# A change to a kernel

A Trainium2 kernel in raw Bass. Each change is traced through the code before it is run; then its result is given, and at the end why.

## The inputs

From the reference program:

~~~python
kernel_name = 'mk_seq_preln_d1_jaxref_r8_a2981b'
_drawn_inputs = setup_inputs
def setup_inputs(seed: int=0):
    np.random.seed(seed)
    _w = jnp.asarray
    def _L0_attn_setup():
        import jax, jax.numpy as jnp
        import numpy as np
        D_K, D_MODEL, NUM_HEADS = (64, 128, 16)
        def _xavier(key, shape):
            fan_in, fan_out = (shape[-2], shape[-1])
            limit = float(np.sqrt(6.0 / (fan_in + fan_out)))
            return jax.random.uniform(key, shape, jnp.float32, -limit, limit)
        key = jax.random.key(seed)
        kx, kq, kk, kv, ko = jax.random.split(key, 5)
        x = jax.random.normal(kx, (2, 256, D_MODEL), dtype=jnp.float32)
        w_q = _xavier(kq, (NUM_HEADS, D_MODEL, D_K))
        w_k = _xavier(kk, (NUM_HEADS, D_MODEL, D_K))
        w_v = _xavier(kv, (NUM_HEADS, D_MODEL, D_K))
        w_o = _xavier(ko, (NUM_HEADS * D_K, D_MODEL))
        return {'x': x, 'w_q': w_q, 'w_k': w_k, 'w_v': w_v, 'w_o': w_o}
    _L0_attn_in = _L0_attn_setup()
    def _L0_ffn_setup():
        import math
        import jax, jax.numpy as jnp
        import numpy as np
        B, S, D, F, E = (8, 256, 128, 512, 8)
        CAPACITY_FACTOR = 1.0
        key = jax.random.key(seed)
        k1, k2, k3, k4 = jax.random.split(key, 4)
        x = jax.random.normal(k1, (B, S, D), dtype=jnp.float32)
        Wr = jax.random.normal(k2, (D, E), dtype=jnp.float32) * (1.0 / math.sqrt(D))
        W1 = jax.random.normal(k3, (E, D, F), dtype=jnp.float32) * (1.0 / math.sqrt(D))
        W2 = jax.random.normal(k4, (E, F, D), dtype=jnp.float32) * (1.0 / math.sqrt(F))
        return {'x': x, 'Wr': Wr, 'W1': W1, 'W2': W2}
    _L0_ffn_in = _L0_ffn_setup()
    _d = {'L0_attn_x': _L0_attn_in['x'], 'L0_attn_w_q': _L0_attn_in['w_q'], 'L0_attn_w_k': _L0_attn_in['w_k'], 'L0_attn_w_v': _L0_attn_in['w_v'], 'L0_attn_w_o': _L0_attn_in['w_o'], 'L0_ffn_Wr': _L0_ffn_in['Wr'], 'L0_ffn_W1': _L0_ffn_in['W1'], 'L0_ffn_W2': _L0_ffn_in['W2']}
    _x0 = _d['L0_attn_x']
    _d['L0_attn_x'] = jax.random.normal(jax.random.fold_in(jax.random.key(seed), 1), (4, 1024, 128), dtype=_x0.dtype)
    del _x0
    return _d
def setup_inputs(seed=0):
    import zlib
    import numpy as np
    out = dict(_drawn_inputs(seed))
    spreads = {}
    factors = {}
    for name, (base, spread) in spreads.items():
        noise = np.random.default_rng([zlib.crc32(name.encode()), seed]).standard_normal(out[name].shape)
        drawn = base * np.exp(spread * noise) if base else spread * noise
        out[name] = jnp.asarray(drawn.astype(out[name].dtype))
    for name, factor in factors.items():
        out[name] = (out[name] * factor).astype(out[name].dtype)
    return out
~~~

## The kernel

This version passes the check below. Parts that the changes do not touch are left out, as marked.

~~~python
from contextlib import ExitStack
import concourse.bass as bass
from concourse import mybir
F32 = mybir.dt.float32
F32R = mybir.dt.float32r
I32 = mybir.dt.int32
U32 = mybir.dt.uint32
BF16 = mybir.dt.bfloat16
ALU = mybir.AluOpType
ACT = mybir.ActivationFunctionType
AX_X = mybir.AxisListType.X
P = 128
HALF = 512
EPS = 1e-5
OCTS = 4
def block_kernel(nc, x_in, w_q, w_k, w_v, w_o, w_r, w_1, w_2, out):
    B, S, D = x_in.shape
    H, _, DK = w_q.shape
    E, _, F = w_1.shape
    T = B * S
    TT = T // P
    QT = S // P
    KT = S // P
    HT = HALF // P
    PAIRS = B * H // 2
    HALVES = 2 * PAIRS
    HP = H // 2
    CAP = -(-T // E)
    FC = F // P
    ST = CAP // P
# ... lines 31 to 35 left out
    out_t = out.rearrange("b (n p) d -> b p n d", p=P)
# ... lines 37 to 40 left out
    W = 2 * D + 2
    slots_d = nc.dram_tensor("tokens_by_slot", (E * CAP, W), F32, kind="Internal").ap()
    out_rows = out.rearrange("b s d -> (b s) d")
    with ExitStack() as ctx:
        def sb(name, shape, dt=F32):
            return ctx.enter_context(nc.sbuf_tensor(name, shape, dt))
        def sem(name):
            return ctx.enter_context(nc.semaphore(name))
        x2 = sb("x2", [P, TT * D])
# ... lines 50 to 53 left out
        moments = sb("moments", [P, 2 * B, QT, 2])
        moment_parts = sb("moment_parts", [P, QT, 6])
        roots = sb("roots", [P, 2 * B, 3, QT])
# ... lines 57 to 82 left out
        wo = [sb(f"wo{i}", [P, D]) for i in range(2)]
# ... lines 84 to 87 left out
        acc = [sb(f"acc{i}", [P, S]) for i in range(2)]
        zr = [sb(f"zr{i}", [P, HALF]) for i in range(2)]
        zT = [sb(f"zT{i}", [P, HALF]) for i in range(2)]
        sums = sb("sums", [P, HALF])
        mxw = [sb(f"mxw{i}", [P, 2 * HT]) for i in range(2)]
        mxt = [sb(f"mxt{i}", [2 * HT, P], F32R) for i in range(2)]
        ones = sb("ones", [P, DK])
        XE = min(E, KT * S // (ST * W))
# ... lines 96 to 98 left out
        def P_tile(kt, p):
            at = (2 * kt + p) * HALF
            return ring[:, at:at + HALF]
        def P_both(kt):
            return ring[:, kt * S:(kt + 1) * S]
        ps_w = ctx.enter_context(nc.psum_tensor("ps_w", [P, 2 * S], F32))
        ps_m = [ctx.enter_context(nc.psum_tensor(f"ps_m{i}", [P, S], F32)) for i in range(2)]
        ps_s = [ps_w[:, i * HALF:(i + 1) * HALF] for i in range(3)]
        ps_z = ps_w[:, 3 * HALF:4 * HALF]
        ps_v = [[m[:, :] for m in ps_m], [ps_w[:, 0:S], ps_w[:, S:2 * S]]]
        lent_qk, lent_turn = ps_m[1][:, 0:HALF], ps_m[1][:, HALF:S]
        lent_out, lent_max = ps_m[0][:, 0:HALF], ps_m[0][:, HALF:S]
# ... lines 111 to 124 left out
        moments_ready = sem("moments_ready")
        root_ready = sem("root_ready")
# ... lines 127 to 152 left out
        sums_done = sem("sums_done")
        sums_copied = sem("sums_copied")
        z_copied = sem("z_copied")
        recip_done = sem("recip_done")
# ... lines 157 to 162 stand in the diff
        w1_loaded = sem("w1_loaded")
        w2_loaded = sem("w2_loaded")
        h2_ready = sem("h2_ready")
        sum_copied = sem("sum_copied")
# ... lines 167 to 175 left out
        index_ready = sem("index_ready")
        scattered = [sem(f"scattered{b}") for b in range(B)]
        residual_stored = sem("residual_stored")
        xe_loaded = [sem(f"xe_loaded{i}") for i in range(XE)]
        xe_turned = sem("xe_turned")
        w1_split = sem("w1_split")
# ... lines 182 to 186 left out
        down_done = sem("down_done")
        ye_ready = sem("ye_ready")
        stored = [sem(f"stored{i}") for i in range(2)]
        def h_tok(b):
            return rows[0][:, :, (b % 2) * D:(b % 2 + 1) * D]
# ... lines 192 to 198 stand in the diff
        first_q = [ps_m[1][:, 0:HALF], ps_s[0]]
# ... lines 200 to 206 stand in the diff
            for j in range(PAIRS):
                pair(j, j % 2, j // HP)
        SPLIT_IN = {0: 0}
        SPLIT_IN.update((HP * b - 2, b) for b in range(1, B))
        def early(j, ahead):
            return j + ahead if 1 <= j + ahead < B else None
        ROUTE_FROM = PAIRS - 9
        assert all(ROUTE_FROM + 2 * b >= HP * (b + 1) + 1 for b in range(1, B - 1)) and ROUTE_FROM + 2 * B <= PAIRS
# ... lines 215 to 221 stand in the diff
        def hot_of(u):
            t = part_of(u)
            return hot_b[:, t.start * E:t.stop * E]
        def steps_of(u, bank):
            nt = ROUTED[u][2]
            return [bank[:, k * QT * E:(k * QT + nt) * E].rearrange("p (t e) -> p t e", e=E) for k in range(3)]
        def known(j, *which):
            return j in which
        @block.sync
        def _(sp):
            for g in range(2):
                sp.dma_start(x2[:, g * HALF:(g + 1) * HALF].rearrange("p (n d) -> p n d", d=D),
                             x_t[0][:, g * HT:(g + 1) * HT, :]).then_inc(x_loaded[0] if g else x_first, 16)
# ... lines 235 to 280 left out
            def place(j, par, use):
# ... lines 282 to 294 left out
                sp.dma_start(keysA[par][p][lo, c].bitcast(F32),
                             qk_rest[s][DK:P, :].bitcast(F32)).then_inc(low_placed[s], 16)
                sp.dma_start(queriesB[par][p][0:DK, c].bitcast(F32),
                             qk_rest[s][0:DK, :].bitcast(F32)).then_inc(low_placed[s], 16)
            def place_max(j, par, h):
                sp.wait_ge(c_copied, 2 * j + h + 1)
                for p in range(2):
                    sp.dma_start(queriesB[par][p][DK:KC, h * HALF:(h + 1) * HALF].bitcast(F32)
                                 .rearrange("o (t q) -> o t q", q=P),
                                 mxt[h][p * HT:(p + 1) * HT, :].bitcast(F32)).then_inc(c_placed, 16)
            def pair(j, par, b):
                nxt = 1 - par
                last = known(j, LAST)
# ... lines 308 to 310 left out
                if not last:
                    if not known(j, 0):
# ... lines 313 to 316 left out
                if not last:
                    if not known(j, 0):
# ... lines 319 to 324 stand in the diff
            in_order(sp, pair)
            sp.wait_ge(scores_ready, UNITS * HALVES)
            sp.dma_start(w1_sb[:, :].rearrange("p (e f) -> p e f", e=E),
                         w_1.rearrange("e d f -> d e f")).then_inc(w1_loaded, 16)
# ... lines 329 to 338 stand in the diff
                if e >= XE:
                    sp.wait_ge(stored[(e - XE) % 2], 16 * ST * ((e - XE) // 2 + 1))
# ... lines 341 to 345 left out
        def _(pool):
# ... lines 347 to 354 left out
            for n in range(4):
                if n > 0:
                    pool.wait_ge(keys_filled, n)
                pool.memset(keysB[n // 2][n % 2][DK:KC, :].bitcast(F32), -1.0).then_inc(keys_filled, 1)
            pool.wait_ge(keys_filled, 4)
            steps = [0]
            def then(ins):
                steps[0] += 1
                ins.then_inc(root_chain, 1)
                pool.wait_ge(root_chain, steps[0])
            def inverse_root(n):
                v, y, t = (roots[:, n, k, :] for k in range(3))
                pool.wait_ge(moments_ready, 2 * n + 2)
                then(pool.tensor_scalar(v, moments[:, n, :, 1], EPS, None, ALU.add))
                then(pool.tensor_scalar(y.bitcast(I32), v.bitcast(I32), -0.5, float(0x5F3759DF), ALU.mult, ALU.add))
                for step in range(3):
                    then(pool.tensor_tensor(t, y, y, ALU.mult))
                    then(pool.tensor_tensor(t, t, v, ALU.mult))
                    then(pool.tensor_scalar(t, t, -0.5, 1.5, ALU.mult, ALU.add))
                    if step < 2:
                        then(pool.tensor_tensor(y, y, t, ALU.mult))
                then(pool.tensor_tensor(y, y, t, ALU.mult))
                then(pool.tensor_tensor(t, moments[:, n, :, 0], y, ALU.mult))
                pool.tensor_scalar(t, t, -1.0, 0.0, ALU.mult, ALU.add).then_inc(root_ready, 1)
            def residual(b):
                pool.wait_ge(h_ready, 2 * b + 2)
                at = x2[:, b * S:(b + 1) * S].rearrange("p (t d) -> p t d", d=D)
                pool.tensor_tensor(at, at, h_tok(b), ALU.add).then_inc(residual_ready, 1)
# ... lines 383 to 390 left out
            def number_rows(b):
                if b == 0:
                    pool.wait_ge(slots_cleared, 16 * (E * CAP // CLEARED))
                if b >= 2:
# ... lines 395 to 404 stand in the diff
                        out=slots_d, in_=rows[b % 2][:, t, :], in_offset=None,
                        out_offset=bass.IndirectOffsetOnAxis(ap=scatter_at[:, i:i + 1].bitcast(U32), axis=0),
                        bounds_check=E * CAP - 1, oob_is_err=False).then_inc(scattered[b], 16)
            def split_low_weights(j, par):
                pool.wait_ge(w_high_split, j - 1)
                pool.tensor_tensor(w_low[par][:, :], wst[par][:, 0:4 * DK], w_high[par][:, :].bitcast(F32),
                                   ALU.subtract).then_inc(w_low_split, 1)
            def split_low_tokens(b, g):
                pool.wait_ge(high_split, 2 * b + g + 1)
                c, at = slice(g * HALF, (g + 1) * HALF), b * S + g * HALF
                pool.tensor_tensor(h_low[:, c], hT[:, at:at + HALF], h_high[:, c].bitcast(F32),
                                   ALU.subtract).then_inc(low_split, 1)
            def add_up(j, h, kt):
                pool.wait_ge(exp_done, 2 * UNITS * j + UNITS * h + 2 * kt + 2)
                if kt == 1:
                    if not (j == 0):
                        pool.wait_ge(sums_done, 2 * j + h - 1)
                    before = P_both(0)
                else:
                    pool.wait_ge(summed, 7 * (2 * j + h) + kt - 1)
                    before = acc[h][:, :]
                pool.tensor_tensor(acc[h][:, :], before, P_both(kt), ALU.add).then_inc(summed, 1)
            def pair(j, par, b):
                for h in range(2):
                    for kt in range(1, KT - LAST_BY_PE if known(j, LAST) and h == 1 else KT):
                        if (h, kt) == (0, 4) and not known(j, LAST - 1, LAST):
                            split_low_weights(j + 2, par)
                        if j in SPLIT_IN and kt == 5:
                            split_low_tokens(SPLIT_IN[j], h)
                        if early(j, 1) is not None and (h, kt) == (1, 1):
                            inverse_root(early(j, 1))
                        if early(j, 0) is not None and (h, kt) == (0, 5):
                            residual(early(j, 0))
                        if routed(j, "a") is not None and (h, kt) == (1, 5):
# ... lines 439 to 453 stand in the diff
                    pool.wait_ge(ye_ready, e * ST + n + 1)
                    pool.indirect_dma_start(
                        out=out_rows, in_=ye[e % 2][:, n * D:(n + 1) * D], in_offset=None,
                        out_offset=bass.IndirectOffsetOnAxis(ap=xe(e)[:, n, W - 1:W].bitcast(U32), axis=0),
                        bounds_check=T - 1, oob_is_err=False).then_inc(stored[e % 2], 16)
        @block.scalar
        def _(act):
            def copy_hT(b, g):
                n = 2 * b + g
                act.wait_ge(h_turned, n + 1)
                act.activation(hT[:, n * HALF:(n + 1) * HALF], turn_bank(b, g),
                               ACT.Copy).then_inc(hT_ready, 1)
            for g in range(2):
                copy_hT(0, g)
            def copy_h2T(b, g):
                if b > 0:
                    act.wait_ge(logits_done, b)
                act.wait_ge(h2_turned, 2 * b + g + 1)
# ... lines 472 to 478 stand in the diff
            def shares(u):
                act.wait_ge(shifted, u + 1)
# ... lines 481 to 487 stand in the diff
                                         bias=roots[:, n, 2, t:t + 1], scale=roots[:, n, 1, t:t + 1])
                ins.then_inc(done, 1)
# ... lines 490 to 494 left out
            def second_norm(b, g):
                act.wait_ge(row_numbers, b + 1)
                normalise(B + b, b, g, lambda t: rows[b % 2][:, t, 0:D], h2_ready)
# ... lines 498 to 502 left out
            def cast_first(done, bank, to, c):
                act.wait_ge(qk_done, done)
                for p, r in enumerate((slice(0, DK), slice(DK, P))):
                    act.activation(to[0][p][r, c], bank[r, :], ACT.Copy).then_inc(first_cast, 1)
            def cast_qk(j, par, use):
                s = use % 2
                bank = qk_bank(j, use)
# ... lines 510 to 519 left out
            def split_high_tokens(b, g):
# ... lines 521 to 523 left out
                c, at = slice(g * HALF, (g + 1) * HALF), b * S + g * HALF
# ... lines 525 to 529 left out
            def copy_max(j, h, bank):
                act.wait_ge(c_turned, 2 * j + h + 1)
                act.activation(mxt[h][:, :], bank[0:2 * HT, 0:P], ACT.Copy).then_inc(c_copied, 1)
            def copy_z(j, h):
# ... lines 534 to 536 left out
                act.activation(zr[h][:, :], ps_z[:, :], ACT.Copy).then_inc(z_copied, 1)
            def copy_sums_out(j, h):
                act.wait_ge(sums_done, 2 * j + h + 1)
                act.wait_ge(z_ready, 2 * j + h)
                act.activation(sums[:, :], ps_s[2][:, :], ACT.Copy).then_inc(sums_copied, 1)
            def unit(j, oct, k):
                h, kt, p = oct // 2, 4 * (oct % 2) + k // 2, k % 2
                if p == 0 and not (known(j, 0) and h == 0):
                    if k == 0:
                        act.wait_ge(pv_done, 4 * j + oct - 1)
                    act.wait_ge(summed, 7 * (2 * j + h - 1) + max(kt, 1))
                act.wait_ge(scores_ready, 2 * UNITS * j + 8 * oct + k + 1)
                act.activation(P_tile(kt, p), ps_s[k % 3][:, :], ACT.Exp, scale=SCALE).then_inc(exp_done, 1)
            def pair(j, par, b):
                nxt = 1 - par
                last = known(j, LAST)
                for oct in range(OCTS):
                    if oct == 0 and not known(j, 0):
                        copy_z(j - 1, 1)
                    if oct == 1 and not known(j, 0):
# ... lines 557 to 563 stand in the diff
                    if known(j, 0) and oct == 0:
                        cast_qk(1, 1, 1)
                    elif oct < 2 and not last:
                        cast_qk(j + 1, nxt, 2 + oct)
                    if oct >= 2 and not known(j, LAST - 1, LAST):
# ... lines 569 to 605 left out
            for g in range(2):
                act.activation(first_keys[:, g * HALF:(g + 1) * HALF], first_k[g], ACT.Copy).then_inc(first_copied, 1)
            copy_max(0, 0, lent_max)
            cast_first(4, first_q[1], queriesA, second_half)
            cast_qk(1, 1, 0)
            copy_v(0, 0, 0, ps_s[2])
# ... lines 612 to 628 stand in the diff
                    act.wait_ge(up_done, FC * (e - 1))
                act.activation(xeT_high[e % 2][:, :], ps_t[e % 2], ACT.Copy).then_inc(xeT_split, 1)
            ps_t = [lent_qk, lent_turn]
            high_tokens(0)
            for e in range(E):
                if e + 1 < E:
                    high_tokens(e + 1)
                if e >= 2:
                    act.wait_ge(down_done, e - 1)
# ... lines 638 to 642 left out
        def _(dve):
            dve.memset(ident[:, :], 1.0).then_inc(dve_consts, 1)
            dve.memset(upper[:, :], 1.0).then_inc(dve_consts, 1)
            dve.memset(ones[:, :], 1.0).then_inc(dve_consts, 1)
            dve.memset(ones_b[:, :], 1.0).then_inc(dve_consts, 1)
            steps = [0]
            def then(ins):
                steps[0] += 1
                ins.then_inc(chain, 1)
                dve.wait_ge(chain, steps[0])
            def find_moments(n, b, g):
                if n > 0:
                    dve.wait_ge(moments_ready, 2 * n + g)
                for t in range(g * HT, (g + 1) * HT):
                    i = b * QT + t
                    ins = dve.bn_stats(moment_parts[:, t, :], x2[:, i * D:(i + 1) * D])
                then(ins)
                for t in range(g * HT, (g + 1) * HT):
                    ins = dve.bn_aggr(moments[:, n, t, :], moment_parts[:, t, :])
                ins.then_inc(moments_ready, 1)
# ... lines 663 to 672 stand in the diff
                    then(dve.tensor_tensor(t, t, v, ALU.mult))
                    then(dve.scalar_tensor_tensor(out=y, in0=t, scalar=1.5, in1=y, op0=ALU.add, op1=ALU.mult))
            def first_norm(g):
                for t in range(g * HT, (g + 1) * HT):
                    ins = dve.tensor_scalar(h_tok(0)[:, t, :], x2[:, t * D:(t + 1) * D], moments[:, 0, t, 0:1],
                                            roots[:, 0, 1, t:t + 1], ALU.subtract, ALU.mult)
# ... lines 679 to 685 stand in the diff
            dve.wait_ge(blank_ready, 1)
            dve.memset(blank[:, W - 1:W].bitcast(I32), T).then_inc(blank_ready, 1)
            def wide(a, nt):
                return a.rearrange("p (t o) -> p t o", o=1).to_broadcast([P, nt, E])
# ... lines 690 to 695 stand in the diff
                top, first_e = (cols[:, k, t] for k in range(2))
                dve.wait_ge(logits_done, u + 1)
                dve.wait_ge(consts, 3)
                then(dve.tensor_reduce(top, made, AX_X, ALU.max))
                dve.tensor_tensor(ex[:, t, :], made, wide(top, nt), ALU.subtract).then_inc(shifted, 1)
                then(dve.tensor_tensor(same, made, wide(top, nt), ALU.is_equal))
                then(dve.scalar_tensor_tensor(out=marked, in0=same, scalar=-float(E), in1=iota_e[:, 0:nt, :],
                                              op0=ALU.mult, op1=ALU.add))
                then(dve.tensor_reduce(first_e, marked, AX_X, ALU.min))
                dve.tensor_tensor(hot_of(u).rearrange("p (t e) -> p t e", e=E), marked, wide(first_e, nt),
                                  ALU.is_equal).then_inc(onehot_ready, 1)
            def add_totals(u):
                dve.wait_ge(onehot_ready, u + 1)
                with nc.allow_low_precision(reason="counts of at most eight tiles are exact"):
                    dve.tensor_reduce(totals[:, u, :], hot_of(u).rearrange("p (t e) -> p e t", e=E), AX_X,
                                      ALU.add).then_inc(totals_ready, 1)
            def find_slots(u, bank):
                nt, t = ROUTED[u][2], part_of(u)
                made, kept, last_step = steps_of(u, bank)
                rank, past = (last_step[:, :, k] for k in range(2))
                first_e, slot = (cols[:, k, t] for k in (1, 2))
                dve.wait_ge(ranks_done, u + 1)
                then(dve.tensor_tensor(kept, made, hot_of(u).rearrange("p (t e) -> p t e", e=E), ALU.mult))
                then(dve.tensor_reduce(rank, kept, AX_X, ALU.add))
                dve.tensor_scalar(past, rank, float(CAP), float(E * CAP), ALU.is_ge, ALU.mult)
                then(dve.scalar_tensor_tensor(out=slot, in0=first_e, scalar=float(CAP), in1=rank,
                                              op0=ALU.mult, op1=ALU.add))
                dve.scalar_tensor_tensor(out=scatter_at[:, t], in0=past, scalar=float(E * CAP), in1=slot,
                                         op0=ALU.add, op1=ALU.add).then_inc(ranks_read, 1)
            def find_shares(u):
                b, t0, nt = ROUTED[u]
                total = cols[:, 3, part_of(u)]
                dve.wait_ge(route_exp, u + 1)
                then(dve.tensor_reduce(total, ex[:, part_of(u), :], AX_X, ALU.add))
                dve.wait_ge(ranks_read, u + 1)
                dve.reciprocal(rows[b % 2][:, t0:t0 + nt, 2 * D], total).then_inc(index_ready, 1)
# ... lines 732 to 738 left out
            def low_first(cast, bank, high, rest, c):
                for p, r in enumerate((slice(0, DK), slice(DK, P))):
                    dve.wait_ge(first_cast, cast + p + 1)
                    dve.tensor_tensor(rest[p][r, c], bank[r, :], high[0][p][r, c].bitcast(F32),
                                      ALU.subtract).then_inc(first_low, 1)
            def reduce_max(v, h, qt, p, banks=0):
                dve.wait_ge(m_done[p], v + 1)
# ... lines 746 to 754 stand in the diff
            def scale_z(j, h):
                dve.wait_ge(recip_done, 4 * (2 * j + h) + 4)
# ... lines 757 to 763 stand in the diff
                at = x2[:, b * S + h * HALF:b * S + (h + 1) * HALF]
                dve.tensor_tensor(at, bank, at, ALU.add).then_inc(wo_added, 1)
            def pair(j, par, b):
                nxt = 1 - par
                first, last = known(j, 0), known(j, LAST)
                before = (j - 1) // HP
# ... lines 770 to 825 left out
            low_qk(1, 0)
            for p in (1, 0):
# ... lines 828 to 850 stand in the diff
            def low_tokens(e):
                dve.wait_ge(xeT_split, e + 1)
                dve.tensor_tensor(xeT_low[e % 2][:, :], ps_t[e % 2], xeT_high[e % 2][:, :].bitcast(F32),
                                  ALU.subtract).then_inc(xeT_ready, 1)
            for e in range(E):
                piece = slice(e * F, (e + 1) * F)
                dve.wait_ge(w1_split, e + 1)
# ... lines 858 to 860 left out
            for e in range(E):
                if e >= 2:
                    dve.wait_ge(down_done, e - 1)
# ... lines 864 to 874 left out
        def _(pe):
            pe.wait_ge(consts, 3)
            pe.wait_ge(dve_consts, 4)
            def spin(times):
                for _ in range(times):
                    pe.matmul(ps_z[:, 0:P], ident[:, :], ident[:, :], start=True, stop=True)
            def turn_h(b, g):
                pe.wait_ge(h_ready, 2 * b + g + 1)
                for i in range(HT):
                    mm = pe.transpose(turn_bank(b, g)[:, i * P:(i + 1) * P], h_tok(b)[:, HT * g + i, :], ident[:, :])
                mm.then_inc(h_turned, 1)
            def project_qk(j, par, use, b):
                half, p = divmod(use, 2)
                w, c = slice(p * P, (p + 1) * P), slice(half * HALF, (half + 1) * HALF)
                bank = qk_bank(j, use)
                if known(j, 1):
                    pe.wait_ge(w_loaded[par], 48)
                    mm = pe.matmul(bank, wst[par][:, w], hT[:, c], start=True, stop=True)
                else:
# ... lines 894 to 897 left out
                    mm = pe.matmul(bank, w_high[par][:, w], h_high[:, c], start=False, stop=True)
                mm.then_inc(qk_done, 1)
            def project_v(j, par, half, b, bank):
                pe.wait_ge(w_loaded[par], 48 * (j // 2) + 48)
                for i in range(HT):
                    t = b * S + half * HALF + i * P
                    mm = pe.matmul(bank[:, i * P:(i + 1) * P], hT[:, t:t + P],
# ... lines 905 to 909 left out
            def max_scores(v, par, h, qt, banks=0):
# ... lines 911 to 915 left out
                for kh in range(2):
                    for p in (1, 0):
                        r = slice(p * DK, (p + 1) * DK)
                        mm = pe.matmul(ps_v[banks][p][:, kh * HALF:(kh + 1) * HALF], queriesA[par][p][r, at:at + P],
# ... lines 920 to 940 left out
            def scores(j, par, oct, k):
                h, kt, p = oct // 2, 4 * (oct % 2) + k // 2, k % 2
# ... lines 943 to 958 left out
            def values(j, par, oct):
# ... lines 960 to 962 left out
                if oct % 2 == 0 and not (known(j, 0) and oct == 0):
                    pe.wait_ge(z_copied, 2 * j + h)
                for i in range(4):
                    kt = 4 * (oct % 2) + i
                    pe.wait_ge(exp_done, 2 * UNITS * j + 8 * oct + 2 * i + 2)
                    for p in range(2):
                        mm = pe.matmul(ps_z[p * DK:(p + 1) * DK, :],
                                       V[par][:, kt * P + p * DK:kt * P + (p + 1) * DK], P_tile(kt, p),
# ... lines 971 to 982 stand in the diff
                pe.wait_ge(z_ready, 2 * j + h + 1)
                for i in range(HT):
                    mm = pe.matmul(bank[:, i * P:(i + 1) * P], zT[h][:, i * P:(i + 1) * P], wo[par][:, :],
                                   start=True, stop=True)
                mm.then_inc(wo_done, 1)
            def turn_h2(b, g):
                pe.wait_ge(h2_ready, 2 * b + g + 1)
                for i in range(HT):
                    mm = pe.transpose(turn2_bank(b, g)[:, i * P:(i + 1) * P], rows[b % 2][:, HT * g + i, 0:D], ident[:, :])
                mm.then_inc(h2_turned, 1)
            def make_logits(u, bank):
                b, t0, nt = ROUTED[u]
                pe.wait_ge(wr_loaded, 16)
                pe.wait_ge(h2T_ready, 2 * b + (t0 + nt) // HT)
                for t in range(nt):
                    mm = pe.matmul(bank[:, t * E:(t + 1) * E], h2T[:, (t0 + t) * P:(t0 + t + 1) * P], wr[:, :],
                                   start=True, stop=True)
                mm.then_inc(logits_done, 1)
            def count_ranks(u, bank):
                nt = ROUTED[u][2]
                made = steps_of(u, bank)[0]
                pe.wait_ge(onehot_ready, u + 1)
                if u > 0:
                    pe.wait_ge(totals_ready, u)
                pe.matmul(bank[:, 0:nt * E], upper[:, :], hot_of(u), start=True, stop=False, skip_group_check=True)
                for t in range(nt - 1):
                    one = hot_of(u)[:, t * E:(t + 1) * E].rearrange("p (o e) -> p o e", o=1)
                    mm = pe.matmul(made[:, t + 1:nt, :], ones_b[:, :], one.to_broadcast([P, nt - 1 - t, E]),
                                   start=False, stop=(u == 0 and t == nt - 2), skip_group_check=True)
                for w in range(u):
                    mm = pe.matmul(made, ones_b[:, :], totals[:, w:w + 1, :].to_broadcast([P, nt, E]),
                                   start=False, stop=(w == u - 1), skip_group_check=True)
                mm.then_inc(ranks_done, 1)
            def pair(j, par, b):
                nxt = 1 - par
                first, last = known(j, 0), known(j, LAST)
                next_b, second_b = (j + 1) // HP, (j + 2) // HP
                for oct in range(OCTS):
                    all_out = 16 * j + 12 + 4 * oct
# ... lines 1022 to 1028 stand in the diff
                        pe.wait_ge(maxed, all_out - 1)
                        project_qk(j + 1, nxt, 1 if first and oct == 0 else 2 + oct, next_b)
                    if oct >= 2 and not known(j, LAST - 1, LAST):
# ... lines 1032 to 1059 left out
                    if visits:
# ... lines 1061 to 1066 left out
                        if not first and oct in (1, 3):
                            pe.wait_ge(wo_added, 2 * j + oct // 2 - 1)
# ... lines 1069 to 1082 left out
                    def visit(v, second):
                        if oct == 0:
                            max_scores(v, par, 1, 2 + second)
                        elif oct < 3:
                            max_scores(v, nxt, 0, 2 * oct - 2 + second)
                        else:
# ... lines 1089 to 1094 stand in the diff
                    if oct == 2:
                        softmax_sums(j, 0)
                    if visits:
                        visit(v + 1, 1)
            spin(16)
# ... lines 1100 to 1121 left out
            project_v(0, 0, 0, 0, ps_s[2])
            project_v(0, 0, 1, 0, ps_z)
            max_scores(5, 0, 1, 1)
# ... lines 1125 to 1138 stand in the diff
                pe.wait_ge(xe_loaded[e % XE], 16 * (e // XE + 1))
                if e >= 2:
                    pe.wait_ge(xeT_ready, e - 1)
                for i in range(ST):
                    mm = pe.transpose(ps_t[e % 2][:, i * P:(i + 1) * P], xe(e)[:, i, 0:D], ident[:, :])
                mm.then_inc(xe_turned, 1)
            def down(e):
                if e >= 2:
                    pe.wait_ge(ye_ready, ST * (e - 1))
                for i in range(2):
                    pe.wait_ge(relu_done[i], FC // 2 * (e + 1))
                for st in range(ST):
                    for c in range(FC):
# ... lines 1152 to 1158 stand in the diff
            for e in range(E):
                if e + 1 < E:
                    turn_tokens(e + 1)
# ... lines 1162 to 1191 left out
~~~

## The check

Each version is built for the chip and then run in the instruction-level simulator with its race detector on. The run must end, and the outputs must be finite and agree with the reference within bounds. A version can fail by a data race, a semaphore race, a deadlock, NaN or inf, wrong values, a read of memory that it has not written, or a refusal by the build. The simulator fills memory that was never written with NaN and refuses most reads of bytes that still belong to an earlier tile.

## Change 1, to the kernel above

~~~diff
--- before.py
+++ after.py
@@ -157,6 +157,10 @@
         z_ready = sem("z_ready")
         wo_done = sem("wo_done")
         wo_added = sem("wo_added")
+        last_scaled = sem("last_scaled")
+        last_out = sem("last_out")
+        last_added = sem("last_added")
+        last_down = sem("last_down")
         blank_ready = sem("blank_ready")
         row_numbers = sem("row_numbers")
         slots_cleared = sem("slots_cleared")
@@ -192,7 +196,9 @@
         def turn_bank(b, g):
             return ps_s[g] if b == 0 else lent_turn
         def turn2_bank(b, g):
-            return lent_qk if (g == 1 and b == B - 1) else lent_turn
+            return ps_s[g] if b == B - 1 else lent_turn
+        def sums_bank(j, h):
+            return lent_qk if (j, h) == (LAST, 0) else ps_s[2]
         def qk_bank(j, use):
             return {(1, 0): ps_s[1], (1, 2): lent_turn}.get((j, use), lent_qk)
         first_k = [ps_m[0][:, g * HALF:(g + 1) * HALF] for g in range(2)]
@@ -200,7 +206,7 @@
         first_keys = ring[:, 0:S]
         first_rest_k, first_rest_q = (a[:, :].bitcast(F32R) for a in acc)
         block = ctx.enter_context(nc.Block())
-        LAST_BY_PE = 2
+        LAST_BY_PE = 4
         CLEAR_FROM, CLEARED = 3, 2 * P
         LAST = PAIRS - 1
         def in_order(engine, pair):
@@ -215,7 +221,7 @@
         def routed(j, role):
             b, odd = divmod(j - ROUTE_FROM - "abcde".index(role), 2)
             return b if odd == 0 and 0 <= b < B - 1 else None
-        ROUTED = [(b, 0, QT) for b in range(B)]
+        ROUTED = [(b, 0, QT) for b in range(B - 1)] + [(B - 1, g * HT, HT) for g in range(2)]
         def part_of(u):
             b, t0, nt = ROUTED[u]
             return slice(b * QT + t0, b * QT + t0 + nt)
@@ -319,6 +325,15 @@
                         sp.wait_ge(wo_done, 2 * j)
                         load_wo(j + 1, nxt)
                     place_max(j + 1, nxt, 0)
+                if j > HP and j % HP == 1:
+                    store_residual(j // HP - 1)
+            def store_residual(b):
+                if b < B - 1:
+                    sp.wait_ge(wo_added, 2 * HP * (b + 1))
+                else:
+                    sp.wait_ge(last_added, 4)
+                sp.dma_start(out_t[b], x2[:, b * S:(b + 1) * S].rearrange("p (n d) -> p n d", d=D)
+                             ).then_inc(residual_stored, 16)
             place_first()
             load_tokens(3)
             sp.dma_start(wr[:, :], w_r).then_inc(wr_loaded, 16)
@@ -329,10 +344,7 @@
             for c in range(FC):
                 sp.dma_start(w2_sb[:, c * E * D:(c + 1) * E * D].rearrange("p (e d) -> p e d", e=E),
                              w_2.rearrange("e (c p) d -> c p e d", p=P)[c]).then_inc(w2_loaded, 16)
-            for b in range(B):
-                sp.wait_ge(wo_added, 2 * HP * (b + 1))
-                sp.dma_start(out_t[b], x2[:, b * S:(b + 1) * S].rearrange("p (n d) -> p n d", d=D)
-                             ).then_inc(residual_stored, 16)
+            store_residual(B - 1)
             for b in range(B):
                 sp.wait_ge(scattered[b], 16 * QT)
             for e in range(E):
@@ -395,10 +407,11 @@
                     pool.wait_ge(scattered[b - 2], 16 * QT)
                 pool.iota(rows[b % 2][:, :, W - 1].bitcast(I32), pattern=[[P, QT]], base=b * S,
                           channel_multiplier=1).then_inc(row_numbers, 1)
-            def scatter(b, tiles):
+            def scatter(u, tiles):
+                b, t0, nt = ROUTED[u]
                 pool.wait_ge(row_numbers, b + 1)
-                pool.wait_ge(index_ready, b + 1)
-                pool.wait_ge(sum_copied, 2 * b + 2)
+                pool.wait_ge(index_ready, u + 1)
+                pool.wait_ge(sum_copied, 2 * b + (t0 + nt) // HT)
                 for t in tiles:
                     i = b * QT + t
                     pool.indirect_dma_start(
@@ -439,15 +452,16 @@
                             inverse_root(B + routed(j, "a"))
                         if routed(j, "b") is not None and (h, kt) == (0, 3):
                             number_rows(routed(j, "b"))
+                        if known(j, LAST) and (h, kt) == (0, 3):
+                            number_rows(B - 1)
                         if routed(j, "d") is not None and h == 1 and kt % 2 == 1:
                             scatter(routed(j, "d"), [kt // 2])
                         if routed(j, "e") is not None and h == 0 and kt % 2 == 1:
                             scatter(routed(j, "e"), [4 + kt // 2])
                         add_up(j, h, kt)
             in_order(pool, pair)
-            inverse_root(2 * B - 1)
-            number_rows(B - 1)
-            scatter(B - 1, range(QT))
+            for g in range(2):
+                scatter(B - 1 + g, range(g * HT, (g + 1) * HT))
             pool.wait_ge(residual_stored, 16 * B)
             for e in range(E):
                 for n in range(ST):
@@ -472,7 +486,7 @@
                 act.activation(h2T[:, g * HALF:(g + 1) * HALF], turn2_bank(b, g),
                                ACT.Copy).then_inc(h2T_ready, 1)
             def copy_sums(b, g):
-                act.wait_ge(h2_ready, 2 * b + 2)
+                act.wait_ge(h2_ready, 2 * b + g + 1)
                 at = b * S + g * HALF
                 act.activation(rows[b % 2][:, g * QT // 2:(g + 1) * QT // 2, D:2 * D],
                                x2[:, at:at + HALF].rearrange("p (t d) -> p t d", d=D), ACT.Copy).then_inc(sum_copied, 1)
@@ -481,7 +495,7 @@
                 e = ex[:, part_of(u), :]
                 act.activation(e, e, ACT.Exp).then_inc(route_exp, 1)
             def normalise(n, b, g, tile, done):
-                act.wait_ge(root_ready, n)
+                act.wait_ge(root_ready, n + g if n == 2 * B - 1 else n)
                 for t in range(g * HT, (g + 1) * HT):
                     i = b * QT + t
                     ins = act.activation(tile(t), x2[:, i * D:(i + 1) * D], ACT.Identity,
@@ -557,7 +571,7 @@
                         copy_sums_out(j - 1, 1)
                     if oct == 2:
                         copy_z(j, 0)
-                    if oct == 3:
+                    if oct == 3 and not last:
                         copy_sums_out(j, 0)
                     for k in range(3):
                         unit(j, oct, k)
@@ -612,17 +626,21 @@
             copy_v(0, 0, 1, ps_z)
             in_order(act, pair)
             copy_z(LAST, 1)
-            for g in range(2):
-                second_norm(B - 1, g)
-            for g in range(2):
-                copy_h2T(B - 1, g)
-            for g in range(2):
-                copy_sums(B - 1, g)
+            def split_high_w1(experts):
+                act.wait_ge(w1_loaded, 16)
+                for e in experts:
+                    piece = slice(e * F, (e + 1) * F)
+                    act.activation(w1_high[:, piece], w1_sb[:, piece], ACT.Copy).then_inc(w1_split, 1)
+            second_norm(B - 1, 0)
+            copy_h2T(B - 1, 0)
+            copy_sums(B - 1, 0)
+            split_high_w1(range(E // 2))
+            second_norm(B - 1, 1)
             shares(B - 1)
-            act.wait_ge(w1_loaded, 16)
-            for e in range(E):
-                piece = slice(e * F, (e + 1) * F)
-                act.activation(w1_high[:, piece], w1_sb[:, piece], ACT.Copy).then_inc(w1_split, 1)
+            copy_h2T(B - 1, 1)
+            copy_sums(B - 1, 1)
+            shares(B)
+            split_high_w1(range(E // 2, E))
             def high_tokens(e):
                 act.wait_ge(xe_turned, e + 1)
                 if e >= 2:
@@ -663,10 +681,10 @@
             def first_moments(b, g):
                 dve.wait_ge(x_first if (b, g) == (0, 0) else x_loaded[b], 16)
                 find_moments(b, b, g)
-            def inverse_root():
-                v, y, t = (roots[:, 0, k, :] for k in range(3))
-                dve.wait_ge(moments_ready, 2)
-                then(dve.tensor_scalar(v, moments[:, 0, :, 1], EPS, None, ALU.add))
+            def inverse_root(n, c):
+                v, y, t = (roots[:, n, k, c] for k in range(3))
+                dve.wait_ge(moments_ready, 2 * n + -(-c.stop // HT))
+                then(dve.tensor_scalar(v, moments[:, n, c, 1], EPS, None, ALU.add))
                 then(dve.tensor_scalar(y.bitcast(I32), v.bitcast(I32), -0.5, float(0x5F3759DF), ALU.mult, ALU.add))
                 for _ in range(3):
                     then(dve.scalar_tensor_tensor(out=t, in0=y, scalar=-0.5, in1=y, op0=ALU.mult, op1=ALU.mult))
@@ -679,7 +697,7 @@
                 ins.then_inc(h_ready, 1)
             for g in range(2):
                 first_moments(0, g)
-            inverse_root()
+            inverse_root(0, slice(0, QT))
             for g in range(2):
                 first_norm(g)
             dve.memset(blank[:, :], 0.0).then_inc(blank_ready, 1)
@@ -690,6 +708,11 @@
             def second_moments(b, g):
                 dve.wait_ge(wo_added, 2 * HP * (b + 1))
                 find_moments(B + b, b, g)
+            def last_root(g):
+                n, c = 2 * B - 1, slice(g * HT, (g + 1) * HT)
+                inverse_root(n, c)
+                dve.scalar_tensor_tensor(out=roots[:, n, 2, c], in0=moments[:, n, c, 0], scalar=-1.0,
+                                         in1=roots[:, n, 1, c], op0=ALU.mult, op1=ALU.mult).then_inc(root_ready, 1)
             def choose(u, bank):
                 nt, t = ROUTED[u][2], part_of(u)
                 made, same, marked = steps_of(u, bank)
@@ -746,9 +769,10 @@
                 dve.tensor_reduce(mxw[h][:, p * HT + qt:p * HT + qt + 1], ps_v[banks][p], AX_X, ALU.max).then_inc(maxed, 1)
             def recip(j, h, quarter):
                 c = slice(quarter * P, (quarter + 1) * P)
-                if known(j, LAST) and h == 1:
-                    dve.wait_ge(sums_done, HALVES)
-                    dve.reciprocal(ps_s[2][:, c], ps_s[2][:, c]).then_inc(recip_done, 1)
+                if known(j, LAST):
+                    dve.wait_ge(sums_done, 2 * j + h + 1)
+                    at = sums_bank(j, h)[:, c]
+                    dve.reciprocal(at, at).then_inc(recip_done, 1)
                 else:
                     dve.wait_ge(sums_copied, 2 * j + h + 1)
                     dve.reciprocal(sums[:, c], sums[:, c]).then_inc(recip_done, 1)
@@ -757,7 +781,7 @@
                 dve.wait_ge(z_copied, 2 * j + h + 1)
                 if not known(j, 0):
                     dve.wait_ge(wo_done, 2 * j + h - 1)
-                by = ps_s[2] if known(j, LAST) and h == 1 else sums
+                by = sums_bank(j, h) if known(j, LAST) else sums
                 dve.tensor_tensor(zT[h][:, :], by[:, :], zr[h][:, :], ALU.mult).then_inc(z_ready, 1)
             def add_out(j, h, b, bank):
                 dve.wait_ge(wo_done, 2 * j + h + 1)
@@ -828,23 +852,54 @@
                 reduce_max(4, 1, 0, p)
             in_order(dve, pair)
             scale_z(LAST, 0)
-            add_out(LAST, 0, B - 1, lent_out)
-            for quarter in range(4):
+            add_out(LAST, 0, B - 1, lent_max)
+            dve.wait_ge(wo_added, 2 * PAIRS - 1)
+            find_moments(2 * B - 1, B - 1, 0)
+            last_root(0)
+            def scale_last(quarter):
+                c = slice(quarter * P, (quarter + 1) * P)
                 recip(LAST, 1, quarter)
-            scale_z(LAST, 1)
-            add_out(LAST, 1, B - 1, lent_qk)
-            for g in range(2):
-                second_moments(B - 1, g)
+                dve.wait_ge(recip_done, 4 * (HALVES - 1) + quarter + 1)
+                if quarter == 0:
+                    dve.wait_ge(z_copied, HALVES)
+                    dve.wait_ge(wo_done, HALVES - 2)
+                dve.tensor_tensor(zT[1][:, c], ps_s[2][:, c], zr[1][:, c], ALU.mult).then_inc(last_scaled, 1)
+            def add_last(quarter):
+                c = slice(quarter * P, (quarter + 1) * P)
+                at = x2[:, T - HALF + quarter * P:T - HALF + (quarter + 1) * P]
+                dve.wait_ge(last_out, quarter + 1)
+                dve.tensor_tensor(at, lent_out[:, c], at, ALU.add).then_inc(last_added, 1)
+                dve.wait_ge(last_added, quarter + 1)
+                return dve.bn_stats(moment_parts[:, HT + quarter, :], at)
+            scale_last(0)
+            scale_last(1)
+            add_last(0)
+            scale_last(2)
+            add_last(1)
+            scale_last(3)
+            add_last(2)
+            then(add_last(3))
+            for t in range(HT, QT):
+                ins = dve.bn_aggr(moments[:, 2 * B - 1, t, :], moment_parts[:, t, :])
+            ins.then_inc(moments_ready, 1)
+            last_root(1)
             choose(B - 1, lent_turn)
+            add_totals(B - 1)
             find_slots(B - 1, lent_turn)
             find_shares(B - 1)
+            choose(B, lent_qk)
+            find_slots(B, lent_qk)
+            find_shares(B)
             ps_t = [lent_qk, lent_turn]
             ps_d = [ps_z[:, :], lent_out]
             def finish(e):
-                dve.wait_ge(down_done, e + 1)
+                if e < E - 1:
+                    dve.wait_ge(down_done, e + 1)
                 if e >= 2:
                     dve.wait_ge(stored[e % 2], 16 * ST * (e // 2))
                 for n in range(ST):
+                    if e == E - 1:
+                        dve.wait_ge(last_down, n + 1)
                     dve.scalar_tensor_tensor(out=ye[e % 2][:, n * D:(n + 1) * D], in0=ps_d[e % 2][:, n * D:(n + 1) * D],
                                              scalar=xe(e)[:, n, 2 * D:2 * D + 1], in1=xe(e)[:, n, D:2 * D],
                                              op0=ALU.mult, op1=ALU.add).then_inc(ye_ready, 1)
@@ -971,12 +1026,15 @@
                                        start=(kt == 0), stop=(kt == KT - 1))
                 mm.then_inc(pv_done, 1)
             def softmax_sums(j, h, by_pe=0):
+                bank = sums_bank(j, h)
+                for kt in range(KT - by_pe, KT):
+                    for p in range(2):
+                        pe.matmul(bank[p * DK:(p + 1) * DK, :], ones[:, :], P_tile(kt, p),
+                                  start=(kt == KT - by_pe), stop=False)
                 pe.wait_ge(summed, 7 * (2 * j + h) + 7 - by_pe)
                 for p in range(2):
-                    parts = [acc[h][:, p * HALF:(p + 1) * HALF]] + [P_tile(kt, p) for kt in range(KT - by_pe, KT)]
-                    for i, part in enumerate(parts):
-                        mm = pe.matmul(ps_s[2][p * DK:(p + 1) * DK, :], ones[:, :], part,
-                                       start=(i == 0), stop=(i == len(parts) - 1))
+                    mm = pe.matmul(bank[p * DK:(p + 1) * DK, :], ones[:, :], acc[h][:, p * HALF:(p + 1) * HALF],
+                                   start=(by_pe == 0), stop=True)
                 mm.then_inc(sums_done, 1)
             def project_out(j, par, h, bank):
                 pe.wait_ge(wo_loaded[par], 16 * (j // 2) + 16)
@@ -1022,7 +1080,7 @@
                     turn = (early(j, 0), oct - 1) if early(j, 0) is not None and oct in (1, 2) else None
                     c = routed(j, "c")
                     for k in range(3):
-                        if k == 2 and (oct == 3 or oct == 1 and not first):
+                        if k == 2 and (oct == 3 and not last or oct == 1 and not first):
                             pe.wait_ge(sums_copied, 2 * j + (oct - 1) // 2)
                         scores(j, par, oct, k)
                     if not last and oct < 2:
@@ -1089,6 +1147,8 @@
                             max_scores(v, nxt, 1, second)
                     if visits:
                         visit(v, 0)
+                    if last and oct == 3:
+                        project_out(LAST, 1, 0, lent_max)
                     values(j, par, oct)
                     if oct == 0 and not first:
                         softmax_sums(j - 1, 1)
@@ -1125,14 +1185,23 @@
             pe.wait_ge(v_copied, 2)
             pe.wait_ge(first_low, 4)
             in_order(pe, pair)
-            project_out(LAST, 1, 0, lent_out)
             softmax_sums(LAST, 1, LAST_BY_PE)
-            project_out(LAST, 1, 1, lent_qk)
-            pe.wait_ge(wo_added, 2 * PAIRS)
-            for g in range(2):
-                turn_h2(B - 1, g)
+            def project_last(quarter):
+                c = slice(quarter * P, (quarter + 1) * P)
+                if quarter == 0:
+                    pe.wait_ge(wo_added, 2 * PAIRS - 2)
+                pe.wait_ge(last_scaled, quarter + 1)
+                pe.matmul(lent_out[:, c], zT[1][:, c], wo[1][:, :], start=True, stop=True).then_inc(last_out, 1)
+            turn_h2(B - 1, 0)
+            project_last(0)
             make_logits(B - 1, lent_turn)
+            for quarter in range(1, 4):
+                project_last(quarter)
+            turn_h2(B - 1, 1)
             count_ranks(B - 1, lent_turn)
+            make_logits(B, lent_qk)
+            count_ranks(B, lent_qk)
+            spin(40)
             ps_t = [lent_qk, lent_turn]
             ps_d = [ps_z[:, :], lent_out]
             def turn_tokens(e):
@@ -1152,7 +1221,10 @@
                         mm = pe.matmul(ps_d[e % 2][:, st * P:(st + 1) * P],
                                        rT[e % 2][:, c * HALF + st * P:c * HALF + (st + 1) * P],
                                        w2_sb[:, (c * E + e) * D:(c * E + e + 1) * D], start=(c == 0), stop=(c == FC - 1))
-                mm.then_inc(down_done, 1)
+                    if e == E - 1:
+                        mm.then_inc(last_down, 1)
+                if e < E - 1:
+                    mm.then_inc(down_done, 1)
             pe.wait_ge(w1_ready, E)
             pe.wait_ge(w2_loaded, 16 * FC)
             turn_tokens(0)
~~~

### Trace

**Step 1. Hunks in order.** Sizes: B=4, S=1024, D=128, E=8, QT=8, HT=4, PAIRS=32, HP=8, LAST=31, HALVES=64, ST=FC=4.
- Four semaphores are added: `last_scaled`, `last_out`, `last_added`, `last_down`.
- `turn2_bank` for the last batch becomes `ps_s[g]`; `sums_bank` puts the sums of (31,0) in `lent_qk`.
- `LAST_BY_PE` goes from 2 to 4. `ROUTED` gains a fifth unit: (3,0,4) and (3,4,4).
- SP stores residuals inside pairs 9, 17, 25 and at the end.
- Pool scatters per unit, moves `number_rows(3)` into pair 31, drops `inverse_root(7)`.
- ACT: looser `copy_sums`, `normalise(7)` waits per half, no `copy_sums_out(31,0)`, a reordered tail, `split_high_w1` in two parts.
- DVE: a general `inverse_root`, `last_root`, PSUM reciprocals for pair 31, a quartered tail, units 3 and 4, a per-tile last `finish`.
- PE: reordered `softmax_sums`, an earlier `project_out(31,0)` into `lent_max`, `project_last`, unit 4, `spin(40)`, `last_down`.

**Step 2. Pool additions in pair 31.** For h=1, `range(1, KT - LAST_BY_PE)` gives kt=1,2,3, so `summed` ends at 441+3=444. PE waits `7*63 + 7 - 4` = 444. Tiles 4 to 7 go through `P_tile(kt, p)` matmuls issued before that wait. They follow `values(31, 1, 3)`, which waited on `exp_done` for each of these tiles. The same waits cover the last exp out of `ps_s[2]`, so the overwrite is ordered. The starts fall once per partition half, and `acc` is added with `start=(by_pe == 0)`, which is False. All eight tiles are counted once.

**Step 3. Sums of (31,0) in `lent_qk`.** Who last read that bank? The projection casts for pair 31, which scores of pair 31 consume before oct 2 ends, and score maxima, consumed through `c_placed` for h=1. The exact score waits are left out. ACT skips `copy_sums_out` at oct 3, and PE's matching wait carries `oct == 3 and not last`. `recip` now waits `sums_done` 63 and inverts in place. `scale_z` takes one PSUM input and one SBUF input, which VectorE allows.

**Step 4. Does the early `project_out(LAST, 1, 0, lent_max)` deadlock?** It waits `z_ready` 63, from `scale_z(LAST, 0)`, after DVE's pair 31. That needs `recip_done` 252, `z_copied` 63 and `wo_done` 61. `copy_z(31, 0)` stands at ACT's oct 2 and depends on values of octs 0 and 1, already issued. Oct 3 scores precede `project_out`, so ACT is not starved. Part of DVE's pair is left out; nothing printed there needs values of oct 3. The order closes without a cycle.

**Step 5. Moments and roots.** `find_moments(7, 3, 0)` waits 14 and raises `moments_ready` to 15. `last_root(0)` waits 14 + ceil(4/4) = 15. The second half's `bn_aggr` gives 16, and `last_root(1)` waits 14 + 2 = 16. `inverse_root(0, slice(0, QT))` waits 2, as before. `root_ready`: Pool gives six, for n=1 to 6; DVE gives the seventh and eighth; ACT waits 7+g. Could DVE's increment come before Pool's sixth? DVE waits `sums_done`, which followed `summed` of pair 31 on Pool, long after n=6 in pair 27. ACT also consumed value 6 before the exps that lead there. The sign is right: `scalar=-1.0` times mean times `roots[:, n, 1, c]`.

**Step 6. Rows and scatters.** `number_rows(3)` waits `scattered[1]`; batch 1 was scattered in pairs 28 and 29. `rows[1]` is therefore free, and ACT's `second_norm` waits `row_numbers` 4. `scatter(3, 0..3)` waits `index_ready` 4 and `sum_copied` 6+1=7; `scatter(4, 4..7)` waits 5 and 8. `copy_sums(3,0)` follows `second_norm(3,0)` through `h2_ready` 7, so all four column groups of a row are present. `scattered[3]` still reaches 128.

**Step 7. Routing units 3 and 4.** PE: logits 3, ranks 3, logits 4, ranks 4. `make_logits(3)` needs `h2T_ready` 7; unit 4 needs 8. `count_ranks(4)` waits `totals_ready` 4, given by the added `add_totals(B - 1)`. It then sums `totals` 0 to 3; that tensor's declaration is left out. ACT's `shares(3)` waits `shifted` 4, then `copy_h2T(3,1)` needs `h2_turned` 8. PE issues that turn before `count_ranks(3)`, so there is no cycle. Unit 4's bank `lent_qk` was last read by `scale_z(LAST, 0)`, ahead of everything on this path.

**Step 8. The quartered tail.** `scale_last(0)` waits `sums_done` 64, `recip_done` 253, `z_copied` 64 and `wo_done` 62, which frees `zT[1]` from `project_out(30, 1)`. `project_last(0)` waits `wo_added` 62. `last_scaled`, `last_out` and `last_added` each run 1 to 4. DVE issues scale 0, scale 1, add 0, scale 2, add 1, scale 3, add 2, add 3, so each add waits on a matmul whose scale is already issued. `z_ready` 64 and `wo_added` 64 no longer occur; no printed wait asks for them, and `store_residual(3)` uses `last_added` 4.

**Step 9. Bank sharing in that tail.** `project_last(1)` writes `lent_out[:, 128:256]` after `last_scaled` 2, while `add_last(0)` reads `lent_out[:, 0:128]`. The Trainium skill's PSUM page says TensorE writing and VectorE reading one bank and quadrant together is a collision on hardware, even at disjoint columns. The bytes are disjoint, and every byte written is ordered before its read by `last_out`. The same shape recurs with `last_down` in `finish(7)`. No semaphore separates the bank accesses: this stays open as a hazard at bank granularity.

**Step 10. Accumulation in those shared banks.** Does a later `start=True` in `lent_out` spoil an earlier quarter? The PSUM page says it clears bits, not data. Each quarter is one complete matmul, or in `down` one finished four-step group, before the next starts. The values survive.

**Step 11. Remaining places.** `spin(40)` overwrites `ps_z` after `last_scaled` 1, hence after `z_copied` 64. Token turns reuse `lent_qk` only after scatters and loads that follow `find_slots(4)`. `down_done` now stops at 7; the largest printed wait is 7, in `finish(6)`. In-pair residual stores wait `wo_added` 16, 32, 48, each reached one pair earlier. `w1_split` still totals 8; whether `w1_high` shares memory with anything is in omitted lines.

**Step 12. Weighing.** Counts, orders and values all close on printed lines. The riskiest new access is DVE's read of a `lent_out` quarter beside PE's write of the next one. At byte level `last_out` and `last_down` close it; at bank level it is unordered. If the detector judges whole banks, that is the first failure, as a data race. Byte-level ordering is complete everywhere else, so the forecast leans to a pass, with that risk kept large.

Verdict before the run: it passes the check (chance of passing: 60 in 100).

### Result

The version failed with a data race.

~~~text
PsumBankConflict: PSUM bank conflict (core 0): PE WRITE(ps_m0) and the earlier DVE READ(ps_m0) both use PSUM bank 4, partitions 0-31, and nothing orders them: the earlier instruction is DVE instruction #1222 and engine PE is only synchronized with DVE instructions through #1221.
Prior Instruction I-10263 : DVE TensorTensor wait:S[last_out]>=1 out=[dt.float32@x2_set+3584:[[4096, 128], [1, 128]]] in=[dt.float32@ps_m0_set:[[1024, 128], [1, 128]], dt.float32@x2_set+3584:[[4096, 128], [1, 128]]] op=AluOpType.add  update:S[last_added]++1
Current Instruction I-18920 :  PE Matmult wait:S[last_scaled]>=2 out=[dt.float32@ps_m0_set+128:[[1024, 128], [1, 128]]] in=[dt.float32@wo1_set:[[128, 128], [1, 128]], dt.float32@zT1_set+128:[[512, 128], [1, 128]]] start_tensor_calc=True stop_tensor_calc=True tile_size=(128, 128) tile_position=(0, 0)  update:S[last_out]++1
~~~

## Trying a fix

Step 9 found this fault. `project_last(1)`, waiting `last_scaled` 2, writes bank 4 while `add_last(0)`, DVE instruction #1222, reads it; PE knows DVE through #1221. PE needs `last_added` before each later quarter. Step 9's second place, `down(7)`, needs `ye_ready` likewise.

~~~diff
--- before.py
+++ after.py
@@ -1192,4 +1192,6 @@
                     pe.wait_ge(wo_added, 2 * PAIRS - 2)
                 pe.wait_ge(last_scaled, quarter + 1)
+                if quarter > 0:
+                    pe.wait_ge(last_added, quarter)
                 pe.matmul(lent_out[:, c], zT[1][:, c], wo[1][:, :], start=True, stop=True).then_inc(last_out, 1)
             turn_h2(B - 1, 0)
@@ -1218,4 +1220,6 @@
                     pe.wait_ge(relu_done[i], FC // 2 * (e + 1))
                 for st in range(ST):
+                    if e == E - 1 and st > 0:
+                        pe.wait_ge(ye_ready, ST * e + st)
                     for c in range(FC):
                         mm = pe.matmul(ps_d[e % 2][:, st * P:(st + 1) * P],
~~~

`last_added` 1 to 3 order each read before the next write. `add_last(q)` needs only `last_out` q+1, so no cycle arises. In `down(7)` the waits are `ye_ready` 29, 30 and 31, reached by `finish(7)` after `last_down` 1, 2 and 3. The left-out order of DVE's relu work before `finish(7)` is the deadlock risk, likely small. Another fault may still be hidden in the routing of units 3 and 4. Chance of passing: 77 in 100.

The patched version passed the check.

The run confirms that both added waits together pass, without deadlock; neither was tested alone, and the patched version was not run on a chip. The patch cures the fault. It gives up the overlap of PE's next quarter with DVE's drain. "`add_last(q)` needs only `last_out` q+1" is too narrow: DVE's queue also puts `scale_last(2)` before `add_last(1)`, without a cycle. "likely small" rested on left-out lines.

## Why change 1 failed

The rule comes from the message and the PSUM page: two engines need an order when they use one bank in one quadrant, whatever the columns.

Before the change, `project_out(LAST, 1, 1, lent_qk)` wrote all columns and raised `wo_done` once, and `add_out` waited for it; `finish(7)` likewise waited for `down_done` 8. Neither tile was drained while part of it was still to be written.

A chip would be harmed when the two overlap: the PSUM page measured TensorE writes against VectorE reads at disjoint columns raising `PSUM_COLLISION`, with colliding reads mostly wrong.

The trace in hindsight. Step 9 cited the collision rule and wrote "No semaphore separates the bank accesses", then left it "open as a hazard". Step 12 is the false step: "If the detector judges whole banks" treated a rule already cited as doubtful, and "the forecast leans to a pass" followed. Its "Counts, orders and values all close on printed lines" is false too, since Step 9 had left this order open. The check fails a version for a data race, and the cited rule goes by bank and quadrant, so byte ordering could not close the case. The printed order `scale_last(1)` before `add_last(0)`, against `pe.wait_ge(last_scaled, quarter + 1)`, settles it without a run.

Step 8 counted the semaphores correctly but tested only that each add has its matmul, not that each matmul waits for the previous add.

Step 9's second place is also real by the same rule, though not run to a message: in the failing version `down(7)` writes further columns of `lent_out` while `finish(7)` reads earlier ones after `last_down`. In the patched version `ye_ready` 29, 30 and 31 hold each later write until the previous read is done.

To carry over. When one PSUM bank is split into column pieces on the same partitions so that VectorE or ScalarE drains one while TensorE writes the next, check for a wait that orders each write after the previous drain, or for separate banks; disjoint columns do not suffice.
